# A change to a kernel

A Trainium2 kernel in Tile. Each change is traced through the code before it is run; then its result is given, and at the end why.

## The inputs

From the reference program:

~~~python
kernel_name = 'mk_seq_preln_d1_jaxref_r8_1a4176'
_drawn_inputs = setup_inputs
def setup_inputs(seed: int=0):
    np.random.seed(seed)
    _w = jnp.asarray
    def _L0_attn_setup():
        import jax, jax.numpy as jnp
        import numpy as np
        NUM_HEADS = 8
        MAXLEN = 256
        NEG = -4294967295.0
        def silu(x):
            return x * jax.nn.sigmoid(x)
        key = jax.random.key(seed)
        ks = jax.random.split(key, 6)
        B, S, D = (4, 256, 128)
        std = 0.02
        return {'x': jax.random.normal(ks[0], (B, S, D), jnp.float32), 'Wq': jax.random.normal(ks[1], (D, D), jnp.float32) * std, 'Wk': jax.random.normal(ks[2], (D, D), jnp.float32) * std, 'Wv': jax.random.normal(ks[3], (D, D), jnp.float32) * std, 'Wu': jax.random.normal(ks[4], (D, D), jnp.float32) * std, 'rel_bias': jax.random.normal(ks[5], (2 * MAXLEN - 1, NUM_HEADS), jnp.float32) * std}
    _L0_attn_in = _L0_attn_setup()
    def _L0_ffn_setup():
        import jax, jax.numpy as jnp
        import numpy as np
        D_MODEL = 128
        HIDDEN = 512
        NUM_EXPERTS = 8
        TOP_K = 2
        key = jax.random.key(seed)
        k_x, k_g, k_in, k_out = jax.random.split(key, 4)
        bound_in = 1.0 / HIDDEN
        bound_out = 1.0 / D_MODEL
        x = jax.random.normal(k_x, (2, 256, D_MODEL), dtype=jnp.float32)
        w_gate = jax.random.uniform(k_g, (NUM_EXPERTS, D_MODEL), dtype=jnp.float32, minval=-D_MODEL ** (-0.5), maxval=D_MODEL ** (-0.5))
        w_in = jax.random.uniform(k_in, (NUM_EXPERTS, HIDDEN, D_MODEL), dtype=jnp.float32, minval=-bound_in, maxval=bound_in)
        w_out = jax.random.uniform(k_out, (NUM_EXPERTS, D_MODEL, HIDDEN), dtype=jnp.float32, minval=-bound_out, maxval=bound_out)
        return {'x': x, 'w_gate': w_gate, 'w_in': w_in, 'w_out': w_out}
    _L0_ffn_in = _L0_ffn_setup()
    _d = {'L0_attn_x': _L0_attn_in['x'], 'L0_attn_Wq': _L0_attn_in['Wq'], 'L0_attn_Wk': _L0_attn_in['Wk'], 'L0_attn_Wv': _L0_attn_in['Wv'], 'L0_attn_Wu': _L0_attn_in['Wu'], 'L0_attn_rel_bias': _L0_attn_in['rel_bias'], 'L0_ffn_w_gate': _L0_ffn_in['w_gate'], 'L0_ffn_w_in': _L0_ffn_in['w_in'], 'L0_ffn_w_out': _L0_ffn_in['w_out']}
    _x0 = _d['L0_attn_x']
    _d['L0_attn_x'] = jax.random.normal(jax.random.fold_in(jax.random.key(seed), 1), (4, 1024, 128), dtype=_x0.dtype)
    del _x0
    return _d
def setup_inputs(seed=0):
    import zlib
    import numpy as np
    out = dict(_drawn_inputs(seed))
    spreads = {}
    factors = {'L0_attn_Wq': 8.0,
     'L0_attn_Wk': 8.0,
     'L0_attn_Wv': 8.0,
     'L0_attn_Wu': 8.0,
     'L0_attn_rel_bias': 8.0,
     'L0_ffn_w_gate': 200.0,
     'L0_ffn_w_in': 200.0,
     'L0_ffn_w_out': 200.0}
    for name, (base, spread) in spreads.items():
        noise = np.random.default_rng([zlib.crc32(name.encode()), seed]).standard_normal(out[name].shape)
        drawn = base * np.exp(spread * noise) if base else spread * noise
        out[name] = jnp.asarray(drawn.astype(out[name].dtype))
    for name, factor in factors.items():
        out[name] = (out[name] * factor).astype(out[name].dtype)
    return out
~~~

## The kernel

This version passes the check below.

~~~python
from contextlib import ExitStack
import concourse.bass as bass
import concourse.tile as tile
from concourse import mybir
from concourse.masks import make_identity
from concourse._compat import with_exitstack
F32 = mybir.dt.float32
BF16 = mybir.dt.bfloat16
AF = mybir.ActivationFunctionType
ALU = mybir.AluOpType
AX = mybir.AxisListType
PSUM = bass.MemoryType.PSUM
DRAM = bass.MemoryType.DRAM
P = 128
H = 8
HD = 16
NQ = 4
MAXLEN = 256
NEAR = 384
TAB = 512
SB = 512
TPB = SB // P
E = 8
HID = 512
EPS = 1e-5
NEG = -4294967295.0
SCALE = 1.0 / HD**0.5
OFF = -3.0e38
EULER = 2.718281828459045
@with_exitstack
def preln_silu_attention_moe(
    ctx: ExitStack,
    tc: tile.TileContext,
    x: bass.AP,
    wq: bass.AP,
    wk: bass.AP,
    wv: bass.AP,
    wu: bass.AP,
    rel_biasT: bass.AP,
    w_gateT: bass.AP,
    w_in: bass.AP,
    w_outT: bass.AP,
    out: bass.AP,
):
    nc = tc.nc
    B, S, D = x.shape
    NR = rel_biasT.shape[1]
    NT = S // P
    NB = S // SB
    NC = HID // P
    cpool = ctx.enter_context(tc.tile_pool(name="cpool", bufs=1))
    xpool = ctx.enter_context(tc.tile_pool(name="xpool", bufs=B))
    bpool = ctx.enter_context(tc.tile_pool(name="bpool", bufs=2))
    wpool = ctx.enter_context(tc.tile_pool(name="wpool", bufs=3))
    spool = ctx.enter_context(tc.tile_pool(name="spool", bufs=2))
    gpool = ctx.enter_context(tc.tile_pool(name="gpool", bufs=2))
    dpool = ctx.enter_context(tc.tile_pool(name="dram", bufs=1, space=DRAM))
    ps_s = ctx.enter_context(tc.tile_pool(name="ps_s", bufs=1, space=PSUM))
    ps_a = ctx.enter_context(tc.tile_pool(name="ps_a", bufs=1, space=PSUM))
    ps_y = ctx.enter_context(tc.tile_pool(name="ps_y", bufs=1, space=PSUM))
    ps_m = ctx.enter_context(tc.tile_pool(name="ps_m", bufs=2, space=PSUM))
    def misc():
        return ps_m.tile([P, SB], F32, tag="misc", name="misc")
    xs = [xpool.tile([P, NT, D], F32, tag="x", name=f"x{b}") for b in range(B)]
    def load_x(b, blk):
        t0 = blk * TPB
        nc.sync.dma_start(
            xs[b][:, t0 : t0 + TPB, :],
            x[b, blk * SB : (blk + 1) * SB, :].rearrange("(i p) d -> p i d", p=P),
        )
    NPAD = MAXLEN - 1 + TAB
    rb = cpool.tile([H, NPAD], F32, tag="rb", name="rb")
    nc.sync.dma_start(rb[:, NPAD - NR :], rel_biasT)
    load_x(0, 0)
    wcat = cpool.tile([P, 4, D], F32, tag="wcat", name="wcat")
    for i, w in ((1, wk), (0, wq), (2, wv), (3, wu)):
        nc.scalar.dma_start(wcat[:, i, :], w)
    nc.vector.tensor_copy(
        rb[:, : NPAD - NR], rb[:, NPAD - NR : NPAD - NR + 1].to_broadcast([H, NPAD - NR])
    )
    gates_d = dpool.tile([B * NB, E, SB], F32, tag="gates_d", name="gates_d")
    ext = dpool.tile([H, NPAD], F32, tag="ext", name="ext")
    nc.sync.dma_start(ext[:, :], rb)
    load_x(0, 1)
    near = cpool.tile([P, 2, NQ, TAB], F32, tag="near", name="near")
    for par in range(2):
        nc.sync.dma_start(
            near[:, par, :, :],
            bass.AP(
                ext.tensor, ext.offset + par * NPAD, [[1, P], [2 * NPAD, NQ], [1, TAB]]
            ),
        )
    cfar = cpool.tile([P, H], F32, tag="cfar", name="cfar")
    nc.scalar.dma_start(
        cfar, bass.AP(rel_biasT.tensor, rel_biasT.offset, [[0, P], [NR, H]])
    )
    def near_of(k0, par, d0, n):
        a = near[:, par, k0, TAB - 1 - d0 : TAB - d0]
        return bass.AP(a.tensor, a.offset, [list(a.ap[0]), [TAB, 2], [-1, n]])
    wgT = cpool.tile([P, E], F32, tag="wgT", name="wgT")
    nc.scalar.dma_start(wgT, w_gateT)
    experts_in = []
    for e0 in range(0, E, 2):
        if e0 in (0, 4):
            load_x(1, e0 // 4)
        if e0 % 4 == 0:
            room = gpool.tile([P, 2, 2, 2, NC, D], F32, tag="wide", name=f"w_in_out_{e0}")
        both = room[:, e0 // 2 % 2]
        for t, w in zip((both[:, 0], both[:, 1]), (w_in, w_outT)):
            nc.sync.dma_start(t, w[e0 : e0 + 2].rearrange("e (c p) d -> p e c d", p=P))
        experts_in.append(both)
    for n in range(2 * NB, B * NB):
        load_x(n // NB, n % NB)
    ident = cpool.tile([P, P], F32, tag="ident", name="ident")
    make_identity(nc, ident)
    mhalf = cpool.tile([P, TPB], F32, tag="mhalf", name="mhalf")
    nc.gpsimd.memset(mhalf, -0.5)
    wk2 = cpool.tile([P, 2, D], F32, tag="wk2", name="wk2")
    nc.vector.memset(wk2, 0.0)
    for par in range(2):
        nc.vector.tensor_copy(
            wk2[:, par, :].rearrange("p (k q c) -> p k q c", k=NQ, q=2)[:, :, par, :],
            wcat[:, 1, :].rearrange("p (k q c) -> p k q c", k=NQ, q=2)[:, :, par, :],
        )
    vps = [cpool.tile([P, NT, 2, NQ, 2, HD], F32, tag=f"vp{i}", name=f"vp{i}") for i in range(2)]
    euler = cpool.tile([P, TPB], F32, tag="euler", name="euler")
    ones8 = cpool.tile([P, H], BF16, tag="ones8", name="ones8")
    rank = cpool.tile([P, TPB, E], F32, tag="rank", name="rank")
    def constants():
        nc.vector.memset(vps[0], 0.0)
        nc.vector.tensor_scalar(cfar, cfar, SCALE, None, ALU.mult)
        nc.gpsimd.memset(ones8, 1.0)
        nc.gpsimd.affine_select(
            out=ones8, in_=ones8, compare_op=ALU.is_ge, fill=0.0,
            base=0, pattern=[[-HD, H]], channel_multiplier=1,
        )
        nc.gpsimd.affine_select(
            out=ones8, in_=ones8, compare_op=ALU.is_ge, fill=0.0,
            base=HD - 1, pattern=[[HD, H]], channel_multiplier=-1,
        )
        for par in range(2):
            diag = near[:, par, :, TAB - P :]
            nc.gpsimd.affine_select(
                out=diag, in_=diag, compare_op=ALU.is_ge, fill=NEG,
                base=P - 1, pattern=[[0, NQ], [-1, P]], channel_multiplier=-1,
            )
        nc.gpsimd.memset(euler, EULER)
        nc.gpsimd.iota(
            rank, pattern=[[0, TPB], [-1, E]], base=E, channel_multiplier=0,
            allow_small_or_imprecise_dtypes=True,
        )
        nc.vector.memset(vps[1], 0.0)
    wfold = cpool.tile([P, E, D], F32, tag="wfold", name="wfold")
    LATER = True
    def fold():
        for e0, both in zip(range(0, E, 2), experts_in):
            for e in range(2):
                yield 0.9, 0.0, 0.27, not LATER
                pt = misc()
                for c in range(NC):
                    nc.tensor.matmul(
                        pt[:, :D], both[:, 0, e, c, :], both[:, 1, e, c, :],
                        start=(c == 0), stop=(c == NC - 1),
                    )
                nc.scalar.copy(wfold[:, e0 + e, :], pt[:, :D])
    def layernorm_T(src, dst, copy):
        yield 0.0, 1.1, 0.0, LATER
        st = spool.tile([P, TPB, 3], F32, tag="st", name="st")
        for i in range(0, TPB, 2):
            nc.vector.bn_stats(
                st[:, i : i + 2, :].rearrange("p i s -> p (i s)"),
                src[:, i : i + 2, :].rearrange("p i d -> p d i"),
            )
        rs = spool.tile([P, TPB], F32, tag="rs", name="rs")
        nc.vector.tensor_scalar(rs, st[:, :, 2], 1.0 / D, EPS, ALU.mult, ALU.add)
        nm = spool.tile([P, TPB], F32, tag="nm", name="nm")
        nc.vector.tensor_scalar(nm, st[:, :, 1], -1.0, None, ALU.mult)
        rstd = spool.tile([P, TPB], F32, tag="rstd", name="rstd")
        nc.gpsimd.tensor_tensor(rstd, rs, mhalf, ALU.pow)
        xn = spool.tile([P, TPB, D], F32, tag="xn", name="xn")
        for i in range(TPB):
            nc.gpsimd.tensor_scalar(
                xn[:, i, :], src[:, i, :], nm[:, i : i + 1], rstd[:, i : i + 1],
                ALU.add, ALU.mult,
            )
        yield 0.0, 0.0, 0.0, LATER
        on_act = copy == nc.scalar.copy
        yield 0.45, 0.0 if on_act else 0.69, 0.58 if on_act else 0.0, LATER
        pt = misc()
        for i in range(TPB):
            nc.tensor.transpose(pt[:, i * P : (i + 1) * P], xn[:, i, :], ident)
        copy(dst, pt)
    batches = {}
    def prepare(b, blk):
        if blk == 0:
            batches[b] = {
                "qT": bpool.tile([P, S], F32, tag="qT", name=f"qT{b}"),
                "kT": bpool.tile([P, 2, S], F32, tag="kT", name=f"kT{b}"),
                "vu": bpool.tile([P, NT, 2 * D], F32, tag="vu", name=f"vu{b}"),
                "vp": vps[b % 2],
            }
        qT, kT, vu, vp = (batches[b][n] for n in ("qT", "kT", "vu", "vp"))
        t0 = blk * TPB
        s0 = blk * SB
        xnT = spool.tile([P, SB], F32, tag="xnT", name="xnT")
        yield from layernorm_T(xs[b][:, t0 : t0 + TPB, :], xnT, nc.scalar.copy)
        for par in range(2):
            yield 0.86, 0.0, 0.6, par == 0
            pt = misc()
            nc.tensor.matmul(pt, wk2[:, par, :], xnT, start=True, stop=True)
            nc.scalar.activation(kT[:, par, s0 : s0 + SB], pt, AF.Silu)
        yield 0.86, 0.7, 0.6, not LATER
        pt = misc()
        nc.tensor.matmul(pt, wcat[:, 0, :], xnT, start=True, stop=True)
        nc.scalar.activation(qT[:, s0 : s0 + SB], pt, AF.Silu)
        nz = spool.tile([P, 2, SB], BF16, tag="nz", name="nz")
        nc.vector.tensor_scalar(nz, kT[:, :, s0 : s0 + SB], 0.0, None, ALU.not_equal)
        for i0 in range(0, TPB, 2):
            yield 0.9, 0.0, 0.6, i0 == 0
            pt = misc()
            for i in range(i0, i0 + 2):
                nc.tensor.matmul(
                    pt[:, (i - i0) * 2 * D : (i - i0 + 1) * 2 * D],
                    xnT[:, i * P : (i + 1) * P],
                    wcat[:, 2:, :].rearrange("p w d -> p (w d)"),
                    start=True, stop=True,
                )
            nc.scalar.activation(
                vu[:, t0 + i0 : t0 + i0 + 2, :].rearrange("p i d -> p (i d)"), pt, AF.Silu
            )
        yield 0.6, 0.19, 0.0, LATER
        pt = misc()
        for i in range(TPB):
            for par in range(2):
                nc.tensor.matmul(
                    pt[:, i * H : (i + 1) * H], nz[:, par, i * P : (i + 1) * P], ones8,
                    start=(par == 0), stop=(par == 1),
                )
        kmask = spool.tile([P, TPB, H], F32, tag="kmask", name="kmask")
        nc.vector.tensor_scalar(
            kmask.rearrange("p i h -> p (i h)"), pt[:, : TPB * H], 0.0, None, ALU.not_equal
        )
        for par in range(2):
            nc.gpsimd.tensor_tensor(
                vp[:, t0 : t0 + TPB, par, :, par, :],
                vu[:, t0 : t0 + TPB, :D].rearrange("p i (k q c) -> p i k q c", k=NQ, q=2)[
                    :, :, :, par, :
                ],
                kmask.rearrange("p i (k q) -> p i k q", q=2)[:, :, :, par]
                .unsqueeze(3)
                .to_broadcast([P, TPB, NQ, HD]),
                ALU.mult,
            )
    def attend(b, blk):
        qT, kT, vp = (batches[b][n] for n in ("qT", "kT", "vp"))
        q0 = blk * SB
        acc = ps_a.tile([P, SB], F32, tag="av", name="av")
        batches[b]["acc", blk] = acc
        def extent(j):
            lo = max(q0, j * P)
            n = q0 + SB - lo
            d0 = lo - j * P
            return lo, n, d0, n if d0 == 0 else max(0, min(n, NEAR - d0))
        def near_columns(unit):
            return sum(extent(j)[3] for _, j in unit)
        jd = blk * TPB
        by_parity = [
            [[(par, j)] for j in range(jd + 1)] + [[(par, jd + 1), (par, jd + 3)]]
            for par in range(2)
        ]
        units = by_parity[0] + by_parity[1] + [[(0, jd + 2), (1, jd + 2)]]
        far = [u for u in units if near_columns(u) < SB // 2]
        rest = [u for u in units if near_columns(u) >= SB // 2]
        units = []
        while far or rest:
            if far:
                units.append(far.pop(0))
            if rest:
                units.append(rest.pop(0))
        last = units[-1][-1]
        def scores(unit):
            ps = ps_s.tile([P, NQ, SB], F32, tag="sc", name="sc")
            w = wpool.tile([P, NQ, SB], F32, tag="w", name="w")
            parts = []
            c = 0
            for par, j in unit:
                lo, n, d0, nn = extent(j)
                for k in range(NQ):
                    nc.tensor.matmul(
                        ps[:, k, c : c + n],
                        kT[k * 32 : (k + 1) * 32, par, j * P : (j + 1) * P],
                        qT[k * 32 : (k + 1) * 32, lo : lo + n],
                        start=True, stop=True,
                    )
                parts.append((par, j, c, n, d0, nn))
                c += n
            for par, j, c, n, d0, nn in parts:
                if nn < n:
                    for k in range(NQ):
                        h = 2 * k + par
                        nc.scalar.activation(
                            w[:, k, c + nn : c + n], ps[:, k, c + nn : c + n], AF.Silu,
                            bias=cfar[:, h : h + 1], scale=SCALE,
                        )
            for k0 in range(0, NQ, 2):
                c1 = 0
                for par, j, c, n, d0, nn in parts:
                    if nn:
                        nc.vector.tensor_tensor(
                            w[:, k0 : k0 + 2, c : c + nn],
                            ps[:, k0 : k0 + 2, c : c + nn],
                            near_of(k0, par, d0, nn),
                            ALU.add,
                        )
                        c1 = c + nn
                if c1:
                    nc.scalar.activation(
                        w[:, k0 : k0 + 2, :c1], w[:, k0 : k0 + 2, :c1], AF.Silu, scale=SCALE
                    )
            return parts, w
        def weigh(parts, w):
            for par, j, c, n, _, _ in parts:
                for k in range(NQ):
                    nc.tensor.matmul(
                        acc[k * 32 : (k + 1) * 32, SB - n :],
                        vp[:, j, par, k, :, :].rearrange("p q c -> p (q c)"),
                        w[:, k, c : c + n],
                        start=((par, j) == (0, 0)), stop=((par, j) == last),
                    )
        def load(unit):
            dve = act = 0.0
            for _, j in unit:
                _, n, _, nn = extent(j)
                if nn:
                    dve += 2 * (0.16 + 0.00208 * nn)
                    act += 2 * (0.1 + 0.0019 * nn)
                if nn < n:
                    act += 4 * (0.12 + 0.00095 * (n - nn))
            return dve, act
        return units, scores, weigh, load
    def weighed(b, blk):
        av_sb = spool.tile([P, SB], F32, tag="av_sb", name="av_sb")
        nc.scalar.copy(av_sb, batches[b]["acc", blk])
        closing[blk].add(finish(b, blk, av_sb))
    def finish(b, blk, av_sb):
        vu = batches[b]["vu"]
        t0 = blk * TPB
        yield 0.45, 0.69, 0.0, LATER
        pt = misc()
        for i in range(TPB):
            nc.tensor.transpose(pt[:, i * P : (i + 1) * P], av_sb[:, i * P : (i + 1) * P], ident)
        at = spool.tile([P, TPB, D], F32, tag="at", name="at")
        nc.vector.tensor_tensor(
            at, pt.rearrange("p (i d) -> p i d", d=D), vu[:, t0 : t0 + TPB, D:], ALU.mult
        )
        nc.gpsimd.tensor_tensor(
            xs[b][:, t0 : t0 + TPB, :], at, xs[b][:, t0 : t0 + TPB, :], ALU.add
        )
        yield from route(b, blk)
    def route(b, blk):
        x2 = xs[b]
        t0 = blk * TPB
        xT = spool.tile([P, SB], F32, tag="x2T", name="x2T")
        yield from layernorm_T(x2[:, t0 : t0 + TPB, :], xT, nc.vector.tensor_copy)
        yield 1.0, 0.19, 0.0, LATER
        pt = misc()
        for i in range(TPB):
            nc.tensor.matmul(
                pt[:, i * E : (i + 1) * E], xT[:, i * P : (i + 1) * P], wgT,
                start=True, stop=True,
            )
        lg = spool.tile([P, TPB, E], F32, tag="lg", name="lg")
        nc.vector.tensor_copy(lg.rearrange("p i e -> p (i e)"), pt[:, : TPB * E])
        def small(tag):
            return spool.tile([P, TPB], F32, tag=tag, name=tag)
        def eight(tag):
            return spool.tile([P, TPB, E], F32, tag=tag, name=tag)
        def wide(t):
            return t.unsqueeze(2).to_broadcast([P, TPB, E])
        def first_of_largest(v, k):
            m = small(f"m{k}")
            nc.vector.tensor_reduce(m, v, AX.X, ALU.max)
            oh = eight(f"oh{k}")
            nc.vector.tensor_tensor(oh, v, wide(m), ALU.is_equal)
            nc.vector.tensor_tensor(oh, oh, rank, ALU.mult)
            top = small(f"top{k}")
            nc.vector.tensor_reduce(top, oh, AX.X, ALU.max)
            nc.vector.tensor_tensor(oh, oh, wide(top), ALU.is_equal)
            return m, oh
        yield 0.0, 1.0, 0.0, LATER
        m1, oh1 = first_of_largest(lg, 1)
        yield 0.0, 1.6, 0.0, not LATER
        rest = eight("rest")
        nc.vector.scalar_tensor_tensor(rest, oh1, OFF, lg, ALU.mult, ALU.add)
        m2, oh2 = first_of_largest(rest, 2)
        d = small("d")
        nc.vector.tensor_tensor(d, m2, m1, ALU.subtract)
        ex = small("ex")
        nc.gpsimd.tensor_tensor(ex, euler, d, ALU.pow)
        yield 0.0, 0.0, 0.0, LATER
        yield 0.0, 1.0, 0.0, LATER
        den = small("den")
        nc.vector.tensor_scalar(den, ex, 1.0, None, ALU.add)
        g1 = small("g1")
        nc.vector.reciprocal(g1, den)
        g2 = small("g2")
        nc.vector.tensor_tensor(g2, ex, g1, ALU.mult)
        nc.vector.tensor_tensor(oh1, oh1, wide(g1), ALU.mult)
        nc.vector.tensor_tensor(oh2, oh2, wide(g2), ALU.mult)
        gates = eight("gates")
        nc.vector.tensor_tensor(gates, oh1, oh2, ALU.add)
        if (b, blk) == (B - 1, NB - 1):
            after.add(experts_at_once(b, blk, xT, gates))
            return
        yield 0.45, 0.0, 0.57, LATER
        pt = misc()
        for i in range(TPB):
            nc.tensor.transpose(pt[:E, i * P : (i + 1) * P], gates[:, i, :], ident)
        gT = spool.tile([E, SB], F32, tag="gT", name="gT")
        nc.scalar.copy(gT, pt[:E, :])
        nc.sync.dma_start(gates_d[b * NB + blk], gT)
        wide_g = gpool.tile([P, E, SB], F32, tag="wide", name="gated")
        nc.sync.dma_start(
            wide_g.rearrange("p e s -> p (e s)"),
            gates_d[b * NB + blk].rearrange("e s -> (e s)").partition_broadcast(P),
        )
        issued = slots_open
        while slots_open < issued + 4:
            yield 0.0, 0.0, 0.0, LATER
        twice = xT.unsqueeze(1).to_broadcast([P, 2, SB])
        for e0 in (0, 2):
            yield 0.0, 1.15, 0.0, e0 > 0
            for eng, e in ((nc.vector, e0), (nc.gpsimd, e0 + 4)):
                eng.tensor_tensor(wide_g[:, e : e + 2, :], wide_g[:, e : e + 2, :], twice, ALU.mult)
        yield 0.0, 0.0, 0.0, LATER
        after.add(experts(b, blk, wide_g))
    def experts(b, blk, gated):
        t0 = blk * TPB
        pt = ps_y.tile([P, SB], F32, tag="y", name="py")
        for i in range(TPB):
            for e0 in range(0, E, 4):
                yield 0.87, 0.0, 0.0, not LATER
                for e in range(e0, e0 + 4):
                    nc.tensor.matmul(
                        pt[:, i * D : (i + 1) * D],
                        gated[:, e, i * P : (i + 1) * P], wfold[:, e, :],
                        start=(e == 0), stop=(e == E - 1),
                    )
        yield 0.0, 0.69, 0.0, LATER
        y = spool.tile([P, TPB, D], F32, tag="y", name="y")
        nc.vector.tensor_tensor(
            y, pt.rearrange("p (i d) -> p i d", d=D), xs[b][:, t0 : t0 + TPB, :], ALU.add
        )
        store(b, blk, y)
    def experts_at_once(b, blk, xT, gates):
        t0 = blk * TPB
        EH = SB // D
        y = spool.tile([P, TPB, D], F32, tag="y", name="y")
        for i in (0, 2, 1, 3):
            if i >= 2:
                gy = spool.tile([P, E, D], F32, tag="gy", name="gy")
            for e0 in range(0, E, EH):
                yield 0.86, 0.69, 0.0, not LATER
                pt = misc()
                nc.tensor.matmul(
                    pt, xT[:, i * P : (i + 1) * P],
                    wfold[:, e0 : e0 + EH, :].rearrange("p e d -> p (e d)"),
                    start=True, stop=True,
                )
                for e in range(e0, e0 + EH):
                    one = pt[:, (e - e0) * D : (e - e0 + 1) * D]
                    gate = gates[:, i, e : e + 1]
                    if i < 2:
                        nc.vector.scalar_tensor_tensor(
                            y[:, i, :], one, gate, xs[b][:, t0 + i, :] if e == 0 else y[:, i, :],
                            ALU.mult, ALU.add,
                        )
                    else:
                        nc.scalar.activation(gy[:, e, :], one, AF.Copy, scale=gate)
            if i >= 2:
                eng = nc.gpsimd if i == 2 else nc.vector
                eng.tensor_tensor(gy[:, :4, :], gy[:, :4, :], gy[:, 4:, :], ALU.add)
                eng.tensor_tensor(gy[:, :2, :], gy[:, :2, :], gy[:, 2:4, :], ALU.add)
                eng.tensor_tensor(gy[:, 0, :], gy[:, 0, :], gy[:, 1, :], ALU.add)
                eng.tensor_tensor(y[:, i, :], gy[:, 0, :], xs[b][:, t0 + i, :], ALU.add)
        store(b, blk, y)
    def store(b, blk, y):
        nc.sync.dma_start(
            out[b, blk * SB : (blk + 1) * SB, :].rearrange("(i p) d -> p i d", p=P), y
        )
    class Lane:
        def __init__(self):
            self.parts = []
            self.ahead = None
        def add(self, part):
            self.parts.append(part)
        def peek(self):
            while self.ahead is None and self.parts:
                self.ahead = next(self.parts[0], None)
                if self.ahead is None:
                    self.parts.pop(0)
            return self.ahead
        def run(self):
            self.ahead = next(self.parts[0], None)
            if self.ahead is None:
                self.parts.pop(0)
    closing = [Lane() for _ in range(NB)]
    before, after = Lane(), Lane()
    lanes = [*closing, before, after]
    SIDE = 1.8
    SLOT = 3.7
    left = [0.0, 0.0, 0.0]
    slots_open = 0
    def open_slot(dve, act):
        nonlocal slots_open
        slots_open += 1
        for i, (had, more) in enumerate(zip(left, (SIDE, SLOT - dve, SLOT - act))):
            left[i] = min(had, 1.2) + more
        ran.clear()
    ran = set()
    def side(most=100.0):
        stopped = set()
        while len(stopped) < len(lanes) and most > 0.0:
            for lane in lanes:
                if lane in stopped:
                    continue
                ahead = lane.peek()
                if (
                    ahead is None
                    or (ahead[-1] and lane in ran)
                    or any(t > 0.0 and t > 2.0 * l for t, l in zip(ahead, left))
                ):
                    stopped.add(lane)
                    continue
                for i in range(3):
                    left[i] -= ahead[i]
                most -= ahead[0]
                lane.run()
                ran.add(lane)
                if most <= 0.0:
                    break
    with tc.manual_schedule():
        before.add(prepare(0, 0))
        while before.peek():
            before.run()
            if batches and "ready" not in batches:
                batches["ready"] = True
                constants()
        pending = None
        for b in range(B):
            for blk in range(NB):
                if (b, blk) == (0, 0):
                    before.add(prepare(0, 1))
                    after.add(fold())
                    before.add(prepare(1, 0))
                    before.add(prepare(1, 1))
                elif blk == 0 and b + 1 < B:
                    before.add(prepare(b + 1, 0))
                    before.add(prepare(b + 1, 1))
                units, scores, weigh, load = attend(b, blk)
                for unit in units:
                    now = scores(unit)
                    open_slot(*load(unit))
                    side(0.8)
                    if pending:
                        pending[0](*pending[1:])
                        if pending[0] is not weigh:
                            weighed(*pending_of)
                    pending = (weigh, *now)
                    side()
                pending_of = b, blk
                if (b, blk) == (0, 0):
                    while before.peek() and len(before.parts) > 2:
                        before.run()
                elif blk == NB - 1:
                    while before.peek():
                        before.run()
        pending[0](*pending[1:])
        slots_open = float("inf")
        for lane in lanes:
            while lane.peek():
                lane.run()
        weighed(B - 1, NB - 1)
        for lane in lanes:
            while lane.peek():
                lane.run()
_INS = [
    "L0_attn_x", "L0_attn_Wq", "L0_attn_Wk", "L0_attn_Wv", "L0_attn_Wu", "L0_attn_rel_bias",
    "L0_ffn_w_gate", "L0_ffn_w_in", "L0_ffn_w_out",
]
def kernel(**inputs):
    import numpy as np
    import concourse.bacc as bacc
    from concourse.bass_utils import run_bass_kernel_spmd
    nc = bacc.Bacc("TRN2", target_bir_lowering=False, num_devices=1)
    arrays, args = {}, []
    for name in _INS:
        a = np.asarray(inputs[name])
        if name == "L0_ffn_w_gate":
            a = a.T
        elif name == "L0_attn_rel_bias":
            a = a[::-1].T
        elif name == "L0_ffn_w_out":
            a = a.transpose(0, 2, 1)
        a = np.ascontiguousarray(a)
        arrays[f"in_{name}"] = a
        args.append(
            nc.dram_tensor(f"in_{name}", a.shape, mybir.dt.from_np(a.dtype), kind="ExternalInput").ap()
        )
    shape = inputs["L0_attn_x"].shape
    args.append(nc.dram_tensor("out_0", shape, F32, kind="ExternalOutput").ap())
    with tile.TileContext(nc) as tc:
        preln_silu_attention_moe(tc, *args)
    r = run_bass_kernel_spmd(nc, [arrays], core_ids=[0])
    return r.results[0]["out_0"]
~~~

## The check

Each version is built for the chip and then run in the instruction-level simulator with its race detector on. The run must end, and the outputs must be finite and agree with the reference within bounds. A version can fail by a data race, a semaphore race, a deadlock, NaN or inf, wrong values, a read of memory that it has not written, or a refusal by the build. The simulator fills memory that was never written with NaN and refuses most reads of bytes that still belong to an earlier tile. Tile gives a tile its slot at its first write; tiles of one tag take their slots in the order in which the code first writes them, while other ready work may be reordered; a deadlock over slots is found when the kernel is built. The race detector takes semaphore waits and drains, with what follows from them, as order. Queue order serves between TensorE's matmuls and transposes, except in the row-tile case below; on another engine it does not order a compute instruction's write after an earlier compute instruction's read, whatever the distance. It also counts as data races, when nothing orders them, two engines on one PSUM bank and 32-partition quadrant, reads included; two matmuls from different row tiles of one tiling mode into one bank and quadrant; and two Pool instructions in which different Q7 cores both read or both write the same 16 partitions, the cores being counted from each operand's start partition. A wait on an engine's compute instruction covers its earlier compute instructions. Most reads of SBUF or PSUM bytes last written under another tensor's name are refused, padding included.

## Change 1, to the kernel above

~~~diff
--- before.py
+++ after.py
@@ -1,3 +1,4 @@
+from collections import defaultdict
 from contextlib import ExitStack
 import concourse.bass as bass
 import concourse.tile as tile
@@ -57,10 +58,11 @@
     dpool = ctx.enter_context(tc.tile_pool(name="dram", bufs=1, space=DRAM))
     ps_s = ctx.enter_context(tc.tile_pool(name="ps_s", bufs=1, space=PSUM))
     ps_a = ctx.enter_context(tc.tile_pool(name="ps_a", bufs=1, space=PSUM))
-    ps_y = ctx.enter_context(tc.tile_pool(name="ps_y", bufs=1, space=PSUM))
     ps_m = ctx.enter_context(tc.tile_pool(name="ps_m", bufs=2, space=PSUM))
     def misc():
         return ps_m.tile([P, SB], F32, tag="misc", name="misc")
+    RING = 5
+    ring = ps_s.tile([P, RING, SB], F32, tag="ring", name="ring")
     xs = [xpool.tile([P, NT, D], F32, tag="x", name=f"x{b}") for b in range(B)]
     def load_x(b, blk):
         t0 = blk * TPB
@@ -94,9 +96,9 @@
     nc.scalar.dma_start(
         cfar, bass.AP(rel_biasT.tensor, rel_biasT.offset, [[0, P], [NR, H]])
     )
-    def near_of(k0, par, d0, n):
+    def near_of(k0, nk, par, d0, n):
         a = near[:, par, k0, TAB - 1 - d0 : TAB - d0]
-        return bass.AP(a.tensor, a.offset, [list(a.ap[0]), [TAB, 2], [-1, n]])
+        return bass.AP(a.tensor, a.offset, [list(a.ap[0]), [TAB, nk], [-1, n]])
     wgT = cpool.tile([P, E], F32, tag="wgT", name="wgT")
     nc.scalar.dma_start(wgT, w_gateT)
     experts_in = []
@@ -150,12 +152,48 @@
             allow_small_or_imprecise_dtypes=True,
         )
         nc.vector.memset(vps[1], 0.0)
+    MISC = "misc"
+    LAGS = {"PE": 0.3, "DVE": 0.1, "ACT": 0.1, "POOL": 0.1, "DMA": 0.0}
+    class Clock:
+        def __init__(self):
+            self.free = dict.fromkeys(LAGS, 0.0)
+            self.done = defaultdict(float)
+            self.read = defaultdict(float)
+            self.miscs = 0
+        def plan(self, ops, keep=False):
+            free, done, read = dict(self.free), {}, {}
+            named = {MISC: f"{MISC}{self.miscs % 2}"}
+            times = []
+            for eng, us, reads, writes in ops:
+                start = free[eng]
+                for r in reads:
+                    r = named.get(r, r)
+                    start = max(start, done.get(r, self.done[r]))
+                for r in writes:
+                    r = named.get(r, r)
+                    start = max(start, read.get(r, self.read[r]))
+                end = free[eng] = start + us
+                times.append((eng, us, start, end))
+                for r in writes:
+                    done[named.get(r, r)] = end + LAGS[eng]
+                for r in reads:
+                    read[named.get(r, r)] = end + LAGS[eng]
+            if keep:
+                self.free = free
+                self.done.update(done)
+                self.read.update(read)
+                self.miscs += any(MISC in writes for _, _, _, writes in ops)
+            return times
+        def run(self, ops):
+            self.plan(ops, keep=True)
+    clock = Clock()
+    units_begun = 0
+    slots_begun = 0
     wfold = cpool.tile([P, E, D], F32, tag="wfold", name="wfold")
-    LATER = True
     def fold():
         for e0, both in zip(range(0, E, 2), experts_in):
             for e in range(2):
-                yield 0.9, 0.0, 0.27, not LATER
+                yield [("PE", 0.9, (), (MISC,)), ("ACT", 0.27, (MISC,), ("wfold",))]
                 pt = misc()
                 for c in range(NC):
                     nc.tensor.matmul(
@@ -163,8 +201,8 @@
                         start=(c == 0), stop=(c == NC - 1),
                     )
                 nc.scalar.copy(wfold[:, e0 + e, :], pt[:, :D])
-    def layernorm_T(src, dst, copy):
-        yield 0.0, 1.1, 0.0, LATER
+    def layernorm_T(src, dst, eng, has, gives):
+        yield [("DVE", 1.1, (has,), (gives + "st",)), ("POOL", 2.8, (gives + "st",), (gives + "xn",))]
         st = spool.tile([P, TPB, 3], F32, tag="st", name="st")
         for i in range(0, TPB, 2):
             nc.vector.bn_stats(
@@ -183,13 +221,11 @@
                 xn[:, i, :], src[:, i, :], nm[:, i : i + 1], rstd[:, i : i + 1],
                 ALU.add, ALU.mult,
             )
-        yield 0.0, 0.0, 0.0, LATER
-        on_act = copy == nc.scalar.copy
-        yield 0.45, 0.0 if on_act else 0.69, 0.58 if on_act else 0.0, LATER
+        yield [("PE", 0.46, (gives + "xn",), (MISC,)), (eng, 0.68, (MISC,), (gives,))]
         pt = misc()
         for i in range(TPB):
             nc.tensor.transpose(pt[:, i * P : (i + 1) * P], xn[:, i, :], ident)
-        copy(dst, pt)
+        (nc.scalar.copy if eng == "ACT" else nc.vector.tensor_copy)(dst, pt)
     batches = {}
     def prepare(b, blk):
         if blk == 0:
@@ -203,20 +239,24 @@
         t0 = blk * TPB
         s0 = blk * SB
         xnT = spool.tile([P, SB], F32, tag="xnT", name="xnT")
-        yield from layernorm_T(xs[b][:, t0 : t0 + TPB, :], xnT, nc.scalar.copy)
+        at = f"{b} {blk}"
+        yield from layernorm_T(xs[b][:, t0 : t0 + TPB, :], xnT, "ACT", "x" + at, "xnT" + at)
         for par in range(2):
-            yield 0.86, 0.0, 0.6, par == 0
+            yield [("PE", 0.86, ("xnT" + at,), (MISC,)), ("ACT", 0.6, (MISC,), ("kT" + at,))]
             pt = misc()
             nc.tensor.matmul(pt, wk2[:, par, :], xnT, start=True, stop=True)
             nc.scalar.activation(kT[:, par, s0 : s0 + SB], pt, AF.Silu)
-        yield 0.86, 0.7, 0.6, not LATER
+        yield [
+            ("PE", 0.86, ("xnT" + at,), (MISC,)), ("ACT", 0.6, (MISC,), ("qT" + at,)),
+            ("DVE", 0.7, ("kT" + at,), ("nz" + at,)),
+        ]
         pt = misc()
         nc.tensor.matmul(pt, wcat[:, 0, :], xnT, start=True, stop=True)
         nc.scalar.activation(qT[:, s0 : s0 + SB], pt, AF.Silu)
         nz = spool.tile([P, 2, SB], BF16, tag="nz", name="nz")
         nc.vector.tensor_scalar(nz, kT[:, :, s0 : s0 + SB], 0.0, None, ALU.not_equal)
         for i0 in range(0, TPB, 2):
-            yield 0.9, 0.0, 0.6, i0 == 0
+            yield [("PE", 0.88, ("xnT" + at,), (MISC,)), ("ACT", 0.6, (MISC,), ("vu" + at,))]
             pt = misc()
             for i in range(i0, i0 + 2):
                 nc.tensor.matmul(
@@ -228,7 +268,10 @@
             nc.scalar.activation(
                 vu[:, t0 + i0 : t0 + i0 + 2, :].rearrange("p i d -> p (i d)"), pt, AF.Silu
             )
-        yield 0.6, 0.19, 0.0, LATER
+        yield [
+            ("PE", 0.45, ("nz" + at,), (MISC,)), ("DVE", 0.19, (MISC,), ("kmask" + at,)),
+            ("POOL", 1.3, ("kmask" + at, "vu" + at), ("vp" + at,)),
+        ]
         pt = misc()
         for i in range(TPB):
             for par in range(2):
@@ -279,46 +322,58 @@
                 units.append(rest.pop(0))
         last = units[-1][-1]
         def scores(unit):
-            ps = ps_s.tile([P, NQ, SB], F32, tag="sc", name="sc")
             w = wpool.tile([P, NQ, SB], F32, tag="w", name="w")
+            nonlocal units_begun
+            banks = [(units_begun * NQ + k) % RING for k in range(NQ)]
+            name = f"w{units_begun % 3}"
+            units_begun += 1
             parts = []
             c = 0
             for par, j in unit:
                 lo, n, d0, nn = extent(j)
                 for k in range(NQ):
                     nc.tensor.matmul(
-                        ps[:, k, c : c + n],
+                        ring[:, banks[k], c : c + n],
                         kT[k * 32 : (k + 1) * 32, par, j * P : (j + 1) * P],
                         qT[k * 32 : (k + 1) * 32, lo : lo + n],
                         start=True, stop=True,
                     )
                 parts.append((par, j, c, n, d0, nn))
                 c += n
+            ops = [("PE", 0.2 + 0.00168 * c, (), tuple(banks))]
             for par, j, c, n, d0, nn in parts:
                 if nn < n:
                     for k in range(NQ):
                         h = 2 * k + par
                         nc.scalar.activation(
-                            w[:, k, c + nn : c + n], ps[:, k, c + nn : c + n], AF.Silu,
+                            w[:, k, c + nn : c + n], ring[:, banks[k], c + nn : c + n], AF.Silu,
                             bias=cfar[:, h : h + 1], scale=SCALE,
                         )
-            for k0 in range(0, NQ, 2):
+                        ops.append(("ACT", 0.11 + 0.00095 * (n - nn), (banks[k],), (name,)))
+            for k0, nk in ((0, 2), (2, 1), (3, 1)) if banks[1] else ((0, 1), (1, 2), (3, 1)):
                 c1 = 0
                 for par, j, c, n, d0, nn in parts:
                     if nn:
                         nc.vector.tensor_tensor(
-                            w[:, k0 : k0 + 2, c : c + nn],
-                            ps[:, k0 : k0 + 2, c : c + nn],
-                            near_of(k0, par, d0, nn),
+                            w[:, k0 : k0 + nk, c : c + nn],
+                            ring[:, banks[k0] : banks[k0] + nk, c : c + nn],
+                            near_of(k0, nk, par, d0, nn),
                             ALU.add,
                         )
+                        ops.append(
+                            ("DVE", 0.16 + 0.00104 * nk * nn, tuple(banks[k0 : k0 + nk]), (name + "sum",))
+                        )
                         c1 = c + nn
-                if c1:
+                if c1 and k0 + nk in (2, 3, 4) and (k0, nk) != (2, 1):
+                    k1 = 2 if k0 + nk == 4 else 0
                     nc.scalar.activation(
-                        w[:, k0 : k0 + 2, :c1], w[:, k0 : k0 + 2, :c1], AF.Silu, scale=SCALE
+                        w[:, k1 : k1 + 2, :c1], w[:, k1 : k1 + 2, :c1], AF.Silu, scale=SCALE
                     )
-            return parts, w
-        def weigh(parts, w):
+                    ops.append(("ACT", 0.1 + 0.0018 * c1, (name + "sum",), (name,)))
+            clock.run(ops)
+            return parts, w, name
+        def weigh(parts, w, name):
+            clock.run([("PE", 0.95, (name,), ("acc",))])
             for par, j, c, n, _, _ in parts:
                 for k in range(NQ):
                     nc.tensor.matmul(
@@ -327,25 +382,20 @@
                         w[:, k, c : c + n],
                         start=((par, j) == (0, 0)), stop=((par, j) == last),
                     )
-        def load(unit):
-            dve = act = 0.0
-            for _, j in unit:
-                _, n, _, nn = extent(j)
-                if nn:
-                    dve += 2 * (0.16 + 0.00208 * nn)
-                    act += 2 * (0.1 + 0.0019 * nn)
-                if nn < n:
-                    act += 4 * (0.12 + 0.00095 * (n - nn))
-            return dve, act
-        return units, scores, weigh, load
+        return units, scores, weigh, near_columns
     def weighed(b, blk):
         av_sb = spool.tile([P, SB], F32, tag="av_sb", name="av_sb")
         nc.scalar.copy(av_sb, batches[b]["acc", blk])
+        clock.run([("ACT", 0.57, ("acc",), (f"av{b} {blk}",))])
         closing[blk].add(finish(b, blk, av_sb))
     def finish(b, blk, av_sb):
         vu = batches[b]["vu"]
         t0 = blk * TPB
-        yield 0.45, 0.69, 0.0, LATER
+        at_ = f"{b} {blk}"
+        yield [
+            ("PE", 0.46, ("av" + at_,), (MISC,)), ("DVE", 0.69, (MISC,), ("at" + at_,)),
+            ("POOL", 1.3, ("at" + at_,), ("x2" + at_,)),
+        ]
         pt = misc()
         for i in range(TPB):
             nc.tensor.transpose(pt[:, i * P : (i + 1) * P], av_sb[:, i * P : (i + 1) * P], ident)
@@ -361,8 +411,9 @@
         x2 = xs[b]
         t0 = blk * TPB
         xT = spool.tile([P, SB], F32, tag="x2T", name="x2T")
-        yield from layernorm_T(x2[:, t0 : t0 + TPB, :], xT, nc.vector.tensor_copy)
-        yield 1.0, 0.19, 0.0, LATER
+        at = f"{b} {blk}"
+        yield from layernorm_T(x2[:, t0 : t0 + TPB, :], xT, "DVE", "x2" + at, "x2T" + at)
+        yield [("PE", 0.95, ("x2T" + at,), (MISC,)), ("DVE", 0.19, (MISC,), ("lg" + at,))]
         pt = misc()
         for i in range(TPB):
             nc.tensor.matmul(
@@ -387,9 +438,9 @@
             nc.vector.tensor_reduce(top, oh, AX.X, ALU.max)
             nc.vector.tensor_tensor(oh, oh, wide(top), ALU.is_equal)
             return m, oh
-        yield 0.0, 1.0, 0.0, LATER
+        yield [("DVE", 1.1, ("lg" + at,), ("m1" + at,))]
         m1, oh1 = first_of_largest(lg, 1)
-        yield 0.0, 1.6, 0.0, not LATER
+        yield [("DVE", 1.5, ("m1" + at,), ("m2" + at,)), ("POOL", 1.02, ("m2" + at,), ("ex" + at,))]
         rest = eight("rest")
         nc.vector.scalar_tensor_tensor(rest, oh1, OFF, lg, ALU.mult, ALU.add)
         m2, oh2 = first_of_largest(rest, 2)
@@ -397,8 +448,7 @@
         nc.vector.tensor_tensor(d, m2, m1, ALU.subtract)
         ex = small("ex")
         nc.gpsimd.tensor_tensor(ex, euler, d, ALU.pow)
-        yield 0.0, 0.0, 0.0, LATER
-        yield 0.0, 1.0, 0.0, LATER
+        yield [("DVE", 1.2, ("ex" + at,), ("gates" + at,))]
         den = small("den")
         nc.vector.tensor_scalar(den, ex, 1.0, None, ALU.add)
         g1 = small("g1")
@@ -412,7 +462,10 @@
         if (b, blk) == (B - 1, NB - 1):
             after.add(experts_at_once(b, blk, xT, gates))
             return
-        yield 0.45, 0.0, 0.57, LATER
+        yield [
+            ("PE", 0.46, ("gates" + at,), (MISC,)), ("ACT", 0.57, (MISC,), ("gT" + at,)),
+            ("DMA", 11.0, ("gT" + at,), ("wide" + at,)),
+        ]
         pt = misc()
         for i in range(TPB):
             nc.tensor.transpose(pt[:E, i * P : (i + 1) * P], gates[:, i, :], ident)
@@ -424,33 +477,28 @@
             wide_g.rearrange("p e s -> p (e s)"),
             gates_d[b * NB + blk].rearrange("e s -> (e s)").partition_broadcast(P),
         )
-        issued = slots_open
-        while slots_open < issued + 4:
-            yield 0.0, 0.0, 0.0, LATER
         twice = xT.unsqueeze(1).to_broadcast([P, 2, SB])
         for e0 in (0, 2):
-            yield 0.0, 1.15, 0.0, e0 > 0
+            yield [
+                ("DVE", 1.3, ("wide" + at,), ("gated" + at,)),
+                ("POOL", 2.45, ("wide" + at,), ("gated" + at,)),
+            ]
             for eng, e in ((nc.vector, e0), (nc.gpsimd, e0 + 4)):
                 eng.tensor_tensor(wide_g[:, e : e + 2, :], wide_g[:, e : e + 2, :], twice, ALU.mult)
-        yield 0.0, 0.0, 0.0, LATER
         after.add(experts(b, blk, wide_g))
     def experts(b, blk, gated):
         t0 = blk * TPB
-        pt = ps_y.tile([P, SB], F32, tag="y", name="py")
+        at = f"{b} {blk}"
+        y = spool.tile([P, TPB, D], F32, tag="y", name="y")
         for i in range(TPB):
-            for e0 in range(0, E, 4):
-                yield 0.87, 0.0, 0.0, not LATER
-                for e in range(e0, e0 + 4):
-                    nc.tensor.matmul(
-                        pt[:, i * D : (i + 1) * D],
-                        gated[:, e, i * P : (i + 1) * P], wfold[:, e, :],
-                        start=(e == 0), stop=(e == E - 1),
-                    )
-        yield 0.0, 0.69, 0.0, LATER
-        y = spool.tile([P, TPB, D], F32, tag="y", name="y")
-        nc.vector.tensor_tensor(
-            y, pt.rearrange("p (i d) -> p i d", d=D), xs[b][:, t0 : t0 + TPB, :], ALU.add
-        )
+            yield [("PE", 1.75, ("gated" + at,), (MISC,)), ("DVE", 0.35, (MISC,), ("y" + at,))]
+            pt = misc()
+            for e in range(E):
+                nc.tensor.matmul(
+                    pt[:, :D], gated[:, e, i * P : (i + 1) * P], wfold[:, e, :],
+                    start=(e == 0), stop=(e == E - 1),
+                )
+            nc.vector.tensor_tensor(y[:, i, :], pt[:, :D], xs[b][:, t0 + i, :], ALU.add)
         store(b, blk, y)
     def experts_at_once(b, blk, xT, gates):
         t0 = blk * TPB
@@ -460,7 +508,10 @@
             if i >= 2:
                 gy = spool.tile([P, E, D], F32, tag="gy", name="gy")
             for e0 in range(0, E, EH):
-                yield 0.86, 0.69, 0.0, not LATER
+                yield [
+                    ("PE", 0.86, (f"gates{b} {blk}",), (MISC,)),
+                    ("DVE" if i < 2 else "ACT", 1.4 if i < 2 else 1.1, (MISC,), (f"y{b} {blk}",)),
+                ]
                 pt = misc()
                 nc.tensor.matmul(
                     pt, xT[:, i * P : (i + 1) * P],
@@ -492,6 +543,8 @@
         def __init__(self):
             self.parts = []
             self.ahead = None
+            self.head = None
+            self.since = 0
         def add(self, part):
             self.parts.append(part)
         def peek(self):
@@ -507,42 +560,51 @@
     closing = [Lane() for _ in range(NB)]
     before, after = Lane(), Lane()
     lanes = [*closing, before, after]
-    SIDE = 1.8
-    SLOT = 3.7
-    left = [0.0, 0.0, 0.0]
-    slots_open = 0
-    def open_slot(dve, act):
-        nonlocal slots_open
-        slots_open += 1
-        for i, (had, more) in enumerate(zip(left, (SIDE, SLOT - dve, SLOT - act))):
-            left[i] = min(had, 1.2) + more
-        ran.clear()
-    ran = set()
-    def side(most=100.0):
-        stopped = set()
-        while len(stopped) < len(lanes) and most > 0.0:
-            for lane in lanes:
-                if lane in stopped:
-                    continue
-                ahead = lane.peek()
-                if (
-                    ahead is None
-                    or (ahead[-1] and lane in ran)
-                    or any(t > 0.0 and t > 2.0 * l for t, l in zip(ahead, left))
-                ):
-                    stopped.add(lane)
-                    continue
-                for i in range(3):
-                    left[i] -= ahead[i]
-                most -= ahead[0]
-                lane.run()
-                ran.add(lane)
-                if most <= 0.0:
+    SIDE = 1.6
+    budget = 0.0
+    def next_needs(ahead):
+        banks, near = ahead
+        begin = max(clock.free["PE"], max(clock.read[k] for k in banks))
+        done = begin + 1.2
+        return begin, {"DVE": done if near else done + 3.0, "ACT": done + 1.2 if near else done}
+    def pick(room, ahead):
+        begin, needs = next_needs(ahead)
+        for lane in lanes:
+            ops = lane.peek()
+            if ops is None:
+                continue
+            if lane.head is not ops:
+                lane.head, lane.since = ops, slots_begun
+            late = 0.4 + 0.4 * (slots_begun - lane.since)
+            for first, (eng, us, start, end) in enumerate(clock.plan(ops)):
+                if not first and start > max(clock.free[eng], clock.free["PE"]) + 0.15:
                     break
+                if eng == "PE" and us > room + 0.5:
+                    break
+                if eng in needs and end > needs[eng] + late:
+                    break
+            else:
+                return lane
+        return None
+    def fill(until, ahead):
+        nonlocal budget
+        while clock.free["PE"] + 0.1 < until():
+            lane = pick(until() - clock.free["PE"], ahead)
+            if lane is None:
+                return
+            budget -= step(lane)
+    def step(lane):
+        ops = lane.peek()
+        clock.run(ops)
+        lane.run()
+        return sum(us for eng, us, _, _ in ops if eng == "PE")
+    def soonest(of):
+        ready = [lane for lane in of if lane.peek()]
+        return min(ready, key=lambda lane: clock.plan(lane.peek())[0][2], default=None)
     with tc.manual_schedule():
         before.add(prepare(0, 0))
         while before.peek():
-            before.run()
+            step(before)
             if batches and "ready" not in batches:
                 batches["ready"] = True
                 constants()
@@ -557,33 +619,39 @@
                 elif blk == 0 and b + 1 < B:
                     before.add(prepare(b + 1, 0))
                     before.add(prepare(b + 1, 1))
-                units, scores, weigh, load = attend(b, blk)
-                for unit in units:
+                units, scores, weigh, near_columns = attend(b, blk)
+                def ahead_of(i):
+                    banks = [(units_begun * NQ + k) % RING for k in range(NQ)]
+                    return banks, near_columns(units[min(i, len(units) - 1)]) > 0
+                for i, unit in enumerate(units):
+                    slots_begun += 1
+                    budget = min(budget, 2.0) + SIDE
+                    ahead = ahead_of(i)
+                    fill(lambda: next_needs(ahead)[0], ahead)
                     now = scores(unit)
-                    open_slot(*load(unit))
-                    side(0.8)
+                    ahead = ahead_of(i + 1)
                     if pending:
+                        fill(lambda: clock.done[pending[3]], ahead)
                         pending[0](*pending[1:])
                         if pending[0] is not weigh:
                             weighed(*pending_of)
                     pending = (weigh, *now)
-                    side()
+                    while budget > 0.0:
+                        lane = pick(budget, ahead)
+                        if lane is None:
+                            break
+                        budget -= step(lane)
                 pending_of = b, blk
                 if (b, blk) == (0, 0):
                     while before.peek() and len(before.parts) > 2:
-                        before.run()
+                        step(before)
                 elif blk == NB - 1:
                     while before.peek():
-                        before.run()
+                        step(before)
         pending[0](*pending[1:])
-        slots_open = float("inf")
-        for lane in lanes:
-            while lane.peek():
-                lane.run()
         weighed(B - 1, NB - 1)
-        for lane in lanes:
-            while lane.peek():
-                lane.run()
+        while (lane := soonest(lanes)) is not None:
+            step(lane)
 _INS = [
     "L0_attn_x", "L0_attn_Wq", "L0_attn_Wk", "L0_attn_Wv", "L0_attn_Wu", "L0_attn_rel_bias",
     "L0_ffn_w_gate", "L0_ffn_w_in", "L0_ffn_w_out",
~~~

### Trace

1. Hunks in order.
 - `defaultdict` import.
 - Pool `ps_y` goes; `ps_s` now holds one `ring` tile [P, 5, 512] F32 with tag "ring".
 - `near_of` takes `nk`.
 - `Clock` is build-time Python only; `fold`, `layernorm_T`, `prepare`, `finish` and `route` yield op lists.
 - `scores` picks banks `(units_begun * NQ + k) % RING` and splits the adds into three.
 - `weigh` takes `name`; `load` goes.
 - `route` loses the four-slot wait after the gate DMA.
 - `experts` uses `misc()` per 128 tokens in place of the `ps_y` tile.
 - `pick`, `fill` and `soonest` replace `side`; the final drain changes.

2. PSUM space. The ring takes 5 × 2 KiB, five banks; `ps_a` takes one and `ps_m` two. That is 8 of 8, as before (4+1+1+2). Each matmul writes at most 512 fp32 of one bank. It fits.

3. Bank rotation by hand. Unit 0 uses 0,1,2,3; unit 1 uses 4,0,1,2; unit 2 uses 3,4,0,1; unit 3 uses 2,3,4,0; unit 4 uses 1,2,3,4; unit 5 repeats unit 0. Does a two-bank slice `ring[:, banks[k0] : banks[k0] + nk, ...]` ever run over the wrap? With `banks[1]` nonzero the only pair is k=0,1: (0,1), (3,4), (2,3), (1,2). With `banks[1] == 0` (unit 1) the pair is k=1,2: banks 0,1. Unit 2 wraps after k=1 and unit 3 after k=2, where the slices are single. No slice reaches bank 5.

4. Activation coverage. Split (0,2),(2,1),(3,1): k0+nk = 2 activates w[0:2], (2,1) is excluded, and 4 activates w[2:4]. Split (0,1),(1,2),(3,1): 1 is skipped, 3 activates w[0:2] after k=0,1,2 are summed, and 4 activates w[2:4]. Each head gets one SiLU after its sum. In a two-part unit, both parts have d0 = 0, so nn = n, and `:c1` crosses no far column. This closes.

5. `near_of` with nk=1 or 2: the AP is [[partition],[TAB,nk],[-1,n]], with k0+nk at most 4. The lowest index is TAB-1-d0-(n-1); d0+n is at most 384 when d0>0, and n is at most 512 when d0=0, so it stays at 0 or above. Shapes agree with `w[:, k0 : k0 + nk, ...]`. One input is in PSUM and one in SBUF, which is legal for the Vector engine.

6. Row tiles. Formerly head k always wrote bank k. Now unit 0 writes bank 0 from rows 0–31 and unit 1 writes it from rows 32–63. Can two row tiles meet in one bank? The Trainium skill's PSUM page warns that different row tiles may not access a bank together and that software must keep them apart. Every unit is 512 columns wide (512; 384+128; 256+256), and every column is read by a near add or a far activation. Those readers wait for the unit 0 matmul, and the unit 1 matmul overwrites the bytes they read, so Tile makes it wait for them. The semaphore chain orders matmul, read, matmul. Within a unit, both parts of head k use the same row tile and bank. DVE and ACT reading one bank of a mixed near/far unit are serialized by the same-bank tracking within a tensor. Closed.

7. Is a stale ring region read? All four banks receive 512 columns in the unit's matmuls before its reads, under the single name `ring`, which is never reallocated. No.

8. `experts`: for each i, eight matmuls go into `pt[:, :D]`, start at e=0 and stop at e=7, in a bank nobody else has open, and DVE then adds `xs[b][:, t0 + i, :]` into `y[:, i, :]`. All four i are written before `store`. The `after` lane runs its parts one after another, so two `y` slots suffice. Removing `ps_y` leaves no user of it.

9. Python names. `nonlocal units_begun` precedes its use in `scores`; the variable exists in the enclosing function. `pending = (weigh, parts, w, name)`, so `pending[3]` is the name and `weigh(*pending[1:])` fits. `finish` keeps its string in `at_`, so the tile `at` is not clobbered. `attend` returns four values and four are unpacked. `fill` ends, since each step consumes a finite generator.

10. Prerequisites of scores. Block (0,0) ends with `len(before.parts) > 2` steps, completing prepare(0,1); each later batch drains `before`. Could `fill`, now ahead of scores, let prepare(b+1,0) overwrite `vps` before the last weigh of (b-1,1)? That write is the last step of prepare, after a layernorm whose Pool part is modelled at 2.8 µs, and the pick requires the first op ready within 0.15 µs. Before that weigh there are two short fills, each ending when PE can continue. About one step of prepare fits, so the order holds.

11. `vu` has two slots: vu(b+1) needs finish(b-1,1) emitted. The closing lanes come first in `lanes`, finish needs only 0.46 µs PE, and its tolerance `late` grows each slot; the vu write lies several prepare steps later. No inversion appears.

12. "wide" slots, two: the two weight rooms, then one per block except the last. wide(0,0) needs fold of experts 0–3. Blocks have 5 and 13 units. finish(0,0) starts in slot 0 of (0,1), and the chain to the gate DMA is about 15 µs of modelled work, some four or more slots of about 3.6 µs. Fold steps of 0.9 µs fit the layernorm stalls of `before` during the five slots of (0,0) and these. If one were late, only the sync DMA would wait; fold needs PE and ACT, while the multiplies that depend on the DMA come 11 modelled µs later. No cycle follows.

13. wide(1,0) needs experts(0,0). Those become ready around slot 9 of (0,1); wide(1,0) is written about ten slots into batch 1, some 14 slots later. Each experts step needs `us > room + 0.5` false, a budget of 1.25 against 1.6 added per slot. Side PE work per batch is about 29 µs against 28.8 µs of budget, with fills and forced steps on top. The margin repeats for later batches. Removing the four-slot wait is covered by the 11 µs model, and the real wait remains Tile's.

14. Other two-slot tags held over yields. `xn` could be held by three lanes at once, but (b,1) and (b+1,0) close five slots apart and a layernorm lasts about two. `x2T` and `oh1` are held by the two closing lanes at most, except that the last block's `x2T` passes to lane `after`. `w` has three slots with at most two live. The final `soonest` drain advances lanes in order of readiness and keeps each lane's order.

15. Weighing. The riskiest new access is the ring write from a different row tile, closed by the reads between in step 6. The remainder is a slot cycle from the heuristic schedule, estimated rather than fully run. No certain fault was found, so a pass is forecast.

Verdict before the run: it passes the check (chance of passing: 77 in 100).

### Result

The version deadlocked.

~~~text
DeadlockException: Deadlock detected!
Tile gated_1987 (needed by I-1988, InstDMACopy from kernel.py::476) is waiting for a slot of tag 'wide' of pool 'gpool' (bufs=2); all of that tag's slots are held by gated_1371, gated_1927.
If the tiles on a line above must be live at the same time, raise bufs= for their tag or give some of them another tag.
  line 680, in kernel: with tile.TileContext(nc) as tc:
~~~

## Trying a fix

Tag `wide` has two slots. The message names a third tile, gated_1987, whose first write is the broadcast DMA I-1988, while gated_1371 and gated_1927 hold both. A slot returns only after `experts` has emitted its last matmul on the tile. `route` now reaches `wide_g` without asking how far lane `after` is. That lane comes last in `lanes`, and `pick` refuses its 1.75 steps unless room is at least 1.25, so a closing lane can overtake it; likely this happened here. Step 13 only estimated the margin, and step 12's claim that merely the sync DMA would wait fails: the build refuses the order. The new pacing, with the four-slot delay removed, set it off. A repair can tie allocation to slots actually returned, including the two weight rooms that `fold` frees. Counting at `wide_g` does so; another fixed delay would not.

~~~diff
--- before.py
+++ after.py
@@ -191,5 +191,7 @@
     slots_begun = 0
     wfold = cpool.tile([P, E, D], F32, tag="wfold", name="wfold")
+    wides_held = 2
     def fold():
+        nonlocal wides_held
         for e0, both in zip(range(0, E, 2), experts_in):
             for e in range(2):
@@ -202,4 +204,6 @@
                     )
                 nc.scalar.copy(wfold[:, e0 + e, :], pt[:, :D])
+            if e0 % 4 == 2:
+                wides_held -= 1
     def layernorm_T(src, dst, eng, has, gives):
         yield [("DVE", 1.1, (has,), (gives + "st",)), ("POOL", 2.8, (gives + "st",), (gives + "xn",))]
@@ -409,4 +413,5 @@
         yield from route(b, blk)
     def route(b, blk):
+        nonlocal wides_held
         x2 = xs[b]
         t0 = blk * TPB
@@ -473,4 +478,7 @@
         nc.scalar.copy(gT, pt[:E, :])
         nc.sync.dma_start(gates_d[b * NB + blk], gT)
+        while wides_held > 1:
+            step(after)
+        wides_held += 1
         wide_g = gpool.tile([P, E, SB], F32, tag="wide", name="gated")
         nc.sync.dma_start(
@@ -488,4 +496,5 @@
         after.add(experts(b, blk, wide_g))
     def experts(b, blk, gated):
+        nonlocal wides_held
         t0 = blk * TPB
         at = f"{b} {blk}"
@@ -500,4 +509,5 @@
                 )
             nc.vector.tensor_tensor(y[:, i, :], pt[:, :D], xs[b][:, t0 + i, :], ALU.add)
+        wides_held -= 1
         store(b, blk, y)
     def experts_at_once(b, blk, xT, gates):
~~~

At most one held `wide` tile lies outside `after`, in the other closing lane, so stepping `after` always brings the count to one before a new write. `route` never runs inside `after`, so no generator re-enters itself. No memory is added. Forced steps shift the modelled clock and thus the order. Remaining risks are the estimated margins: `xn` shared by three lanes, `vu`, and the overwrite of `vps` before its last weigh, which this fault may have hidden. Chance of passing: 77 in 100.

The patched version passed the check.

The run confirms that counting holders before `wide_g` is written removes the slot deadlock; the patched version was not run on a chip. The patch cures the fault. It gives up `pick`'s choice at that point, and the forced steps are not charged to `budget`. "with the four-slot delay removed" blames a wait that stood after that tile's first write; its share was not tested alone. `xn`, `vu` and `vps` still rest on pacing.

## Why change 1 failed

Under `tc.manual_schedule()` the lanes decide code order on each engine, so the last reader that frees a slot must not stand behind the write that needs it or behind work that waits for that write. The order of picks was not run, and which blocks the three tiles belong to is not printed. Before the change no line guarded the slots either: only the pacing as a whole, of which the half-steps of 0.87, the allowance of 1.8 and the tolerance `2.0 * l` were parts, kept `experts` early enough.

On a chip. The build stops while the instructions are being ordered, so no program exists and nothing reaches a chip.

The trace in hindsight. Step 13 went wrong. It set "about 29 µs against 28.8 µs of budget" and then wrote "The margin repeats for later batches". Recounted, side PE work per block is 5.25 for prepare, 2.33 for closing and 7.0 for experts, so 29.16 per batch, against 18 × 1.6 = 28.8. That is no margin. Nor do the fills simply come "on top": `fill` does not stop at an empty budget, but it charges its steps with `budget -= step(lane)`, and a debt carries into later slots. Only the forced `before` steps and the final drain go uncharged. Further, `min(budget, 2.0)`, the lateness tests and the lane order only reduce what `after` is sure to get. Of the gated tiles that reuse an earlier gated tile's slot, step 13 examined wide(1,0) alone, though each later one had the same unguarded write.

Step 12 assumed that after a late slot "only the sync DMA would wait". In manual order the release must be able to come before the waiting write.

Among the things that slowed the old closing lanes was `ahead[-1] and lane in ran`, which held most of their steps to one a slot. Which part of the old pacing was decisive was not run. The removed four-slot wait could delay a later route in its lane, but it did not guard the allocation above it. Step 15 left the slot risk to an estimate; the patched version replaces that estimate with a count of held tiles, weight rooms included.

To carry over. When a change replaces the pacing of lanes under a manual schedule, check for each tag whether any line forces the last reader of an old tile to be emitted before the first write that needs its slot. Without such a line, a time estimate does not close the question; the order of picks has to be followed through.
